# A change to a kernel

A Trainium2 kernel in raw Bass. Each change is traced through the code before it is run; then its result is given, and at the end why.

## The inputs

From the reference program:

~~~python
kernel_name = 'mk_dlrm_tower_d1_rec_r8_974bc6'
~~~

The reference program's inputs, by name, type and shape:

~~~text
dense_ctx: float32 [1024, 16]
ids: int32 [1024, 32]
tbl_0: float32 [125000, 64]
tbl_1: float32 [1000, 64]
tbl_2: float32 [1250, 64]
tbl_3: float32 [1000, 64]
tbl_4: float32 [1250, 64]
tbl_5: float32 [12500, 64]
tbl_6: float32 [1250, 64]
tbl_7: float32 [12500, 64]
tbl_8: float32 [1250, 64]
tbl_9: float32 [1000, 64]
tbl_10: float32 [1000, 64]
tbl_11: float32 [1000, 64]
tbl_12: float32 [1250, 64]
tbl_13: float32 [1250, 64]
tbl_14: float32 [125000, 64]
tbl_15: float32 [125000, 64]
tbl_16: float32 [12500, 64]
tbl_17: float32 [1000, 64]
tbl_18: float32 [12500, 64]
tbl_19: float32 [1000, 64]
tbl_20: float32 [1000, 64]
tbl_21: float32 [1000, 64]
tbl_22: float32 [1000, 64]
tbl_23: float32 [12500, 64]
tbl_24: float32 [12500, 64]
tbl_25: float32 [12500, 64]
tbl_26: float32 [1250, 64]
tbl_27: float32 [1250, 64]
tbl_28: float32 [1000, 64]
tbl_29: float32 [1250, 64]
tbl_30: float32 [1000, 64]
tbl_31: float32 [1250, 64]
W_top1: float32 [544, 512]
b_top1: float32 [512]
W_top2: float32 [512, 256]
b_top2: float32 [256]
W_top3: float32 [256, 1]
L0_rec_kernels: float32 [496, 64, 64]
~~~

## The kernel

This version passes the check below.

~~~python
from contextlib import ExitStack
import concourse.bass as bass
from concourse import mybir
SAMPLES, FEATURES, DIM = 1024, 32, 64
PAIRS = FEATURES * (FEATURES - 1) // 2
DENSE = 16
HIN, H1, H2 = FEATURES + PAIRS + DENSE, 512, 256
ROWS = 128
TILES = SAMPLES // ROWS
GF = 4
GROUPS = FEATURES // GF
GCOLS = GF * DIM
BANK = 512
BANK_PAIRS = BANK // DIM
UNIT_PAIRS = 16
UNIT_COLS = UNIT_PAIRS * DIM
Y_SLOTS = 3
T_SLOTS = 3
XT_SLOTS = 4
BLOCKS = 2
CHUNK_PAIRS = 16
CHUNK_COLS = CHUNK_PAIRS * DIM
CHUNKS = PAIRS // CHUNK_PAIRS
K_SLOTS = 3
K_AHEAD = 8
KB = -(-HIN // 128)
KLAST = HIN - (KB - 1) * 128
DVE_OP, DVE_PAIR = 65, 67
ACT_PAIR, ACT_COPY = 240, 500
ACT_BACKLOG = 300
FOLD_MIN_PAIRS = 12
def first_pair(i):
    return i * (FEATURES - 1) - i * (i - 1) // 2
def plan_units():
    steps = []
    for r in range(GROUPS):
        g = GROUPS - 1 - r
        rows = [i for i in range(GF * g + GF - 1, GF * g - 1, -1) if i < FEATURES - 1]
        units, small = [], []
        def close():
            if small:
                p0 = first_pair(small[-1])
                units.append((p0, sum(FEATURES - 1 - i for i in small),
                              [(i, i + 1, FEATURES - 1 - i, first_pair(i) - p0) for i in reversed(small)]))
                small.clear()
        for i in rows:
            n = FEATURES - 1 - i
            if sum(FEATURES - 1 - k for k in small) + n > UNIT_PAIRS:
                close()
            if n <= UNIT_PAIRS:
                small.append(i)
            else:
                half = (n + 1) // 2
                units.append((first_pair(i), half, [(i, i + 1, half, 0)]))
                units.append((first_pair(i) + half, n - half, [(i, i + 1 + half, n - half, 0)]))
        close()
        steps.append(units)
    return steps
STEPS = plan_units()
UNITS = [(r, unit) for r, step in enumerate(STEPS) for unit in step]
UPT = len(UNITS)
assert UPT % Y_SLOTS == 0 and UPT % T_SLOTS == 0
FIRST_UNIT = [sum(len(s) for s in STEPS[:r]) for r in range(GROUPS)]
FOLDED = [u for u in range(UPT) if u % 2 == 0 and UNITS[u][1][1] >= FOLD_MIN_PAIRS]
FPT = len(FOLDED)
TURN_AT = [(-18, -15), (-12, -9), (-7, -4), (0, 2), (5, 7), (10, 12), (15, 17), (19, 21)]
HIGH_AT = [max(TURN_AT[r][0] - 6, TURN_AT[r - 2][1] - 1 - (UPT if r < 2 else 0)) for r in range(GROUPS)]
LOW_AT = [p + 1 for p in HIGH_AT]
MLP_PLAN = [(("h1", 0), [4]), (("h1", 1), [8])]
MLP_PLAN += [(("l1", n), [12 + 10 * n + b for b in (0, 1, 3, 4, 6)]) for n in range(H1 // 128)]
MLP_PLAN += [(("h0", 0), [52]), (("h0", 1), [56])]
MLP_PLAN += [(("l2", n), [60 + 8 * n + b for b in (0, 1, 3, 4)]) for n in range(H2 // 128)] + [(("l3", 0), [76])]
MLP_PARTS = [part for part, _ in MLP_PLAN if part[0] != "h0"]
MLP_LAST = [(("h1", 0), [4]), (("h1", 1), [8])]
MLP_LAST += [(("l1", n), [12 + 7 * n + b for b in range(KB)]) for n in range(H1 // 128)]
MLP_LAST += [(("l2", n), [41 + 7 * n + b for b in range(H1 // 128)]) for n in range(H2 // 128)] + [(("l3", 0), [55])]
MLP_LAST += [(("h0", 0), [58]), (("h0", 1), [61])]
MLP_LAST += [(("s1", 0), [64 + b for b in range(H1 // 128)]), (("s2", 0), [72, 73]), (("s3", 0), [76]), (("turn", 1), [81])]
SOLO_PARTS = [("s1", 0), ("s2", 0), ("s3", 0), ("turn", 1), ("turn0", 1), ("s1", 1), ("s2", 1), ("s3", 1)]
BLOCK0_UNIT = 1 + max(u for u, (_, (p0, pairs, _)) in enumerate(UNITS) if FEATURES + p0 + pairs > 128)
CHUNK_OF = [(PAIRS - 1 - unit[0]) // CHUNK_PAIRS for _, unit in UNITS]
def is_own(part):
    return part[0] == "h0" or part in SOLO_PARTS
def turns_at(u):
    return [(int(p < 0), r, half) for r, turns in enumerate(TURN_AT) for half, p in enumerate(turns) if p % UPT == u]
def keeps_at(u):
    return (turns_at(0) if u == 0 else []) + (turns_at(u + 1) if u + 1 < UPT else [])
def highs_at(u):
    return [(int(p < 0), r) for r, p in enumerate(HIGH_AT) if p % UPT == u]
def share_out():
    shares, backlog = [], 0
    for u, (_, (_, pairs, segments)) in enumerate(UNITS):
        other = len(highs_at(u)) + len(turns_at(u))
        other += sum(units[-1] % UPT == u for part, units in MLP_PLAN) / 2
        a = pairs + 1
        while True:
            a -= 1
            pair = DVE_PAIR / 2 if u in FOLDED else DVE_PAIR
            dve = DVE_OP * (len(segments) + 1) + DVE_PAIR * pairs + pair * (pairs - a)
            now = backlog + ACT_PAIR * a + ACT_COPY * other - dve
            if now <= ACT_BACKLOG or a == 0:
                break
        backlog = max(now, 0)
        shares.append(min(a, pairs - 1))
    return shares
ACT_PAIRS = share_out()
ACT_SUMS = [sum(1 for a in ACT_PAIRS[:u + 1] if a) for u in range(UPT)]
APT = ACT_SUMS[-1]
def tower_kernel(nc, dense_ctx, ids, tables, W1, b1, W2, b2, W3, K, out):
    f32, f32r, i32 = mybir.dt.float32, mybir.dt.float32r, mybir.dt.int32
    ALU = mybir.AluOpType
    ACT = mybir.ActivationFunctionType
    X_AXIS = mybir.AxisListType.X
    ids_v = ids.rearrange("(t p) f -> t p f", p=ROWS)
    dense_v = dense_ctx.rearrange("(t p) c -> t p c", p=ROWS)
    out_v = out.rearrange("(m k p) o -> m p (k o)", k=2, p=ROWS)
    ctx = ExitStack()
    with ctx:
        def sb(name, shape, dt):
            return ctx.enter_context(nc.sbuf_tensor(name, shape, dt))
        def ps(name, cols):
            return ctx.enter_context(nc.psum_tensor(name, [128, cols], f32))
        def sem(name):
            return ctx.enter_context(nc.semaphore(name))
        k_split = sb("k_split", [128, PAIRS * DIM], f32r)
        x = sb("x", [128, 2, FEATURES * DIM], f32)
        x_hi = sb("x_hi", [128, BLOCKS, GF, 2, DIM], f32r)
        x_lo = sb("x_lo", [128, BLOCKS, GF, 2, DIM], f32r)
        xt = sb("xt", [128, XT_SLOTS, GF, 2, ROWS], f32r)
        prod = sb("prod", [128, T_SLOTS, UNIT_COLS], f32)
        h_in = sb("h_in", [128, 2, HIN], f32)
        scratch = sb("scratch", [128, K_SLOTS * CHUNK_COLS], f32)
        hin_t = scratch[:, 0:KB * 256].rearrange("p (k b) -> p k b", k=KB)
        h1_t = scratch[:, KB * 256:KB * 256 + 4 * 256].rearrange("p (k b) -> p k b", k=4)
        h2_t = scratch[:, KB * 256 + 4 * 256:KB * 256 + 6 * 256].rearrange("p (k b) -> p k b", k=2)
        w1 = sb("w1", [128, KB, H1], f32)
        w2 = sb("w2", [128, H1 // 128, H2], f32)
        w3 = sb("w3", [128, H2 // 128], f32)
        bias1 = sb("bias1", [128, H1 // 128], f32)
        bias2 = sb("bias2", [128, H2 // 128], f32)
        ids_sb = sb("ids_sb", [128, 2, FEATURES], i32)
        ident = sb("ident", [128, 128], f32)
        ident_r = sb("ident_r", [128, 128], f32r)
        y_out = sb("y_out", [128, 2], f32)
        y = [ps(f"y{n}", UNIT_COLS) for n in range(Y_SLOTS)]
        x_bank, mlp_bank = ps("x_bank", BANK), ps("mlp_bank", BANK)
        tail_banks = [mlp_bank[:, 0:ROWS], x_bank[:, 0:ROWS], y[0][:, 0:ROWS], y[1][:, 0:ROWS]]
        turn0_bank = y[2][:, 0:ROWS]
        ident_made = sem("ident_made")
        ident_ready = sem("ident_ready")
        k_in = [sem(f"k_in{n}") for n in range(K_SLOTS)]
        k_hi_done = sem("k_hi_done")
        k_ready = sem("k_ready")
        weights_in = sem("weights_in")
        ids_in = [sem(f"ids_in{n}") for n in range(2)]
        gathered = [[sem(f"gathered{k}_{r}") for r in range(GROUPS)] for k in range(2)]
        x_hi_done = sem("x_hi_done")
        x_lo_done = sem("x_lo_done")
        xt_filled = sem("xt_filled")
        xt_ready = sem("xt_ready")
        y_ready = sem("y_ready")
        prod_done = sem("prod_done")
        dve_summed = sem("dve_summed")
        act_summed = sem("act_summed")
        folded = sem("folded")
        z_done = sem("z_done")
        dense_in = [sem(f"dense_in{n}") for n in range(2)]
        h0_filled = sem("h0_filled")
        h0_drained = sem("h0_drained")
        mlp_filled = sem("mlp_filled")
        mlp_drained = sem("mlp_drained")
        solo_filled = sem("solo_filled")
        solo_drained = sem("solo_drained")
        tail_filled = sem("tail_filled")
        out_done = sem("out_done")
        block = ctx.enter_context(nc.Block())
        def wait(eng, semaphore, value):
            if not isinstance(value, int) or value > 0:
                eng.wait_ge(semaphore, value)
        def filled(m, part):
            if part[0] == "h0":
                return h0_filled, 2 * m + part[1] + 1
            if part in SOLO_PARTS:
                done = SOLO_PARTS[:SOLO_PARTS.index(part) + 1]
                return solo_filled, sum(p != ("s1", 1) for p in done)
            return mlp_filled, m * len(MLP_PARTS) + MLP_PARTS.index(part) + 1
        def drained(m, part):
            semaphore, value = filled(m, part)
            if semaphore is solo_filled:
                return solo_drained, SOLO_PARTS.index(part) + 1
            return (h0_drained if semaphore is h0_filled else mlp_drained), value
        def turned(m, k):
            return filled(m, (f"h{k}", 1))
        def twice(cols):
            return cols.rearrange("b (f k d) -> b f k d", f=GF, k=1).to_broadcast([128, GF, 2, DIM])
        def pairs_of_tiles(eng, body):
            body(0, True, False)
            with eng.Fori(1, TILES // 2 - 1) as m:
                body(m, False, False)
            body(TILES // 2 - 1, False, True)
        @block.sync
        def _(sp):
            for c in range(CHUNKS):
                if c >= K_SLOTS:
                    sp.wait_ge(k_ready, c - K_SLOTS + 1)
                p0 = PAIRS - (c + 1) * CHUNK_PAIRS
                src = K[p0:p0 + CHUNK_PAIRS].rearrange("p d e -> d p e")
                s = c % K_SLOTS
                dst = scratch[0:DIM, s * CHUNK_COLS:(s + 1) * CHUNK_COLS]
                sp.dma_start(dst.rearrange("d (p e) -> d p e", e=DIM), src).then_inc(k_in[s], 16)
            full = (KB - 1) * 128
            sp.dma_start(w1[:, 0:KB - 1, :], W1[0:full].rearrange("(k p) n -> p k n", p=128)).then_inc(weights_in, 16)
            sp.dma_start(w1[0:KLAST, KB - 1, :], W1[full:HIN]).then_inc(weights_in, 16)
            sp.dma_start(w2[:, :, :], W2.rearrange("(k p) n -> p k n", p=128)).then_inc(weights_in, 16)
            sp.dma_start(w3[:, :], W3.rearrange("(k p) o -> p (k o)", p=128), allow_slow_non_contiguous=True).then_inc(weights_in, 16)
            sp.dma_start(bias1[:, :], b1.rearrange("(k p) -> p k", p=128), allow_slow_non_contiguous=True).then_inc(weights_in, 16)
            sp.dma_start(bias2[:, :], b2.rearrange("(k p) -> p k", p=128), allow_slow_non_contiguous=True).then_inc(weights_in, 16)
            def body(m, first, last):
                for k in range(2):
                    if not first:
                        sp.wait_ge(*turned(m - 1, k))
                    sp.dma_start(h_in[:, k, FEATURES + PAIRS:HIN], dense_v[2 * m + k]).then_inc(dense_in[k], 16)
                if not first:
                    store(m - 1)
            def store(m, written=("l3", 0)):
                sp.wait_ge(*drained(m, written))
                sp.dma_start(out_v[m], y_out[:, :], allow_slow_non_contiguous=True).then_inc(out_done, 16)
            pairs_of_tiles(sp, body)
            store(TILES // 2 - 1, ("s3", 1))
            sp.wait_ge(out_done, 16 * (TILES // 2))
        @block.gpsimd
        def _(pool):
            nc.gpsimd.memset(ident[:, :], 0.0).then_inc(ident_made, 1)
            pool.wait_ge(ident_made, 1)
            nc.gpsimd.affine_select(out=ident[:, :], in_=ident[:, :], compare_op=ALU.not_equal, fill=1.0,
                                    base=0, pattern=[[-1, 128]], channel_multiplier=1).then_inc(ident_made, 1)
            def load_ids(t, k):
                pool.dma_start(ids_sb[:, k, :], ids_v[t]).then_inc(ids_in[k], 16)
            def gather(k, r, n):
                f = GF * (GROUPS - 1 - r) + n
                nc.gpsimd.indirect_dma_start(
                    x[:, k, f * DIM:(f + 1) * DIM], None, tables[f],
                    bass.IndirectOffsetOnAxis(ap=ids_sb[:, k, f:f + 1], axis=0)).then_inc(gathered[k][r], 16)
            def low_part(m, k, r):
                q = (2 * m + k) * GROUPS + r
                g = GROUPS - 1 - r
                wait(pool, gathered[k][r], (m + 1) * 16 * GF)
                wait(pool, x_hi_done, q + 1)
                wait(pool, xt_filled, 2 * (q + 1 - BLOCKS))
                nc.gpsimd.tensor_tensor(x_lo[:, r % BLOCKS], twice(x[:, k, g * GCOLS:(g + 1) * GCOLS]),
                                        x_hi[:, r % BLOCKS].bitcast(f32), ALU.subtract).then_inc(x_lo_done, 1)
            def x_free(m2, k2):
                wait(pool, ids_in[k2], (m2 + 1) * 16)
                before = 2 * m2 + k2 - 1
                wait(pool, prod_done, before * UPT)
                wait(pool, z_done, before)
                pool.nop(nofuse=True)
            def fold(t, u):
                wait(pool, prod_done, t * UPT + u + 1)
                pairs = prod[:, u % T_SLOTS, 0:(UNITS[u][1][1] - ACT_PAIRS[u]) * DIM].rearrange("b (p e) -> b p e", e=DIM)
                nc.gpsimd.tensor_tensor(pairs[:, :, 0:DIM // 2], pairs[:, :, 0:DIM // 2], pairs[:, :, DIM // 2:DIM],
                                        ALU.add).then_inc(folded, 1)
            def tile(m, k, m2, k2, more, first, last):
                for u in range(UPT):
                    for r in range(GROUPS):
                        if LOW_AT[r] == u and not (first and r < GROUPS - 1):
                            low_part(m, k, r)
                            if r == GROUPS - 1 and more:
                                load_ids(2 * m + k + 2, k)
                        if LOW_AT[r] + UPT == u and not last:
                            low_part(m2, k2, r)
                    if u == 0 and not last:
                        x_free(m2, k2)
                    if not last:
                        for n in range(u * FEATURES // (UPT - 1), min((u + 1) * FEATURES // (UPT - 1), FEATURES)):
                            gather(k2, n // GF, n % GF)
                    if u in FOLDED and not first:
                        fold(2 * m + k, u)
            load_ids(0, 0)
            load_ids(1, 1)
            pool.wait_ge(ids_in[0], 16)
            for r in range(GROUPS):
                for n in range(GF):
                    gather(0, r, n)
                if r:
                    low_part(0, 0, r - 1)
            def body(m, first, last):
                tile(m, 0, m, 1, not last, first, False)
                tile(m, 1, m + 1, 0, not last, False, last)
            pairs_of_tiles(pool, body)
        @block.tensor
        def _(pe):
            def transpose_x(m, k, r, half):
                q = (2 * m + k) * GROUPS + r
                wait(pe, x_lo_done, q + 1)
                wait(pe, xt_ready, 2 * q + half)
                for f in range(2):
                    for n, part in enumerate((x_hi, x_lo)):
                        place = (2 * f + n) * ROWS
                        last = nc.tensor.matmul(x_bank[:, place:place + ROWS],
                                                part[:, r % BLOCKS, 2 * half + f].rearrange("b k d -> b (k d)"),
                                                ident_r[:, :], start=True, stop=True)
                last.then_inc(xt_filled, 1)
            def make_y(m, k, u, first):
                t = 2 * m + k
                r, (p0, pairs, segments) = UNITS[u]
                if u == FIRST_UNIT[r]:
                    wait(pe, xt_ready, 2 * (t * GROUPS + r + 1))
                if first and k == 0:
                    pe.wait_ge(k_ready, CHUNK_OF[u] + 1)
                wait(pe, prod_done, t * UPT + u + 1 - Y_SLOTS)
                dst = y[u % Y_SLOTS]
                for i, _, count, place in segments:
                    cuts = [place] + [c for c in (BANK_PAIRS,) if place < c < place + count] + [place + count]
                    for part in range(2):
                        for a, b in zip(cuts, cuts[1:]):
                            last = nc.tensor.matmul(
                                dst[:, a * DIM:b * DIM], xt[:, r % XT_SLOTS, i % GF, part, :],
                                k_split[:, (p0 + a) * DIM:(p0 + b) * DIM], start=part == 0, stop=part == 1)
                last.then_inc(y_ready, 1)
            def layer1(dst, k, n, block, start, stop):
                rows = 128 if block < KB - 1 else KLAST
                return nc.tensor.matmul(dst, w1[0:rows, block, n * 128:(n + 1) * 128],
                                        hin_t[0:rows, block, k * ROWS:(k + 1) * ROWS], start=start, stop=stop)
            def mlp_step(m, part, b, before):
                kind, n = part
                last_one = True
                if b == 0 and before:
                    pe.wait_ge(*drained(*before))
                if kind in ("h0", "h1"):
                    k = int(kind[1])
                    if n == 0:
                        t = 2 * m + k
                        wait(pe, dve_summed, (t + 1) * UPT)
                        wait(pe, act_summed, (t + 1) * APT)
                        wait(pe, z_done, t + 1)
                        wait(pe, dense_in[k], (m + 1) * 16)
                    for j in range(KB - 1) if n == 0 else [KB - 1]:
                        cols = slice(j * 128, min((j + 1) * 128, HIN))
                        place = j % (KB - 1) * ROWS
                        done = nc.tensor.transpose(mlp_bank[0:cols.stop - cols.start, place:place + ROWS],
                                                   h_in[:, k, cols], ident[:, :])
                elif kind == "turn":
                    t = 2 * m + 1
                    pe.wait_ge(dve_summed, t * UPT + BLOCK0_UNIT)
                    pe.wait_ge(act_summed, t * APT + ACT_SUMS[BLOCK0_UNIT - 1])
                    pe.wait_ge(dense_in[1], (m + 1) * 16)
                    for j in range(1, KB):
                        cols = slice(j * 128, min((j + 1) * 128, HIN))
                        done = nc.tensor.transpose(mlp_bank[0:cols.stop - cols.start, (j - 1) * ROWS:j * ROWS],
                                                   h_in[:, 1, cols], ident[:, :])
                elif kind == "turn0":
                    pe.wait_ge(dve_summed, (2 * m + 2) * UPT)
                    pe.wait_ge(act_summed, (2 * m + 2) * APT)
                    pe.wait_ge(z_done, 2 * m + 2)
                    done = nc.tensor.transpose(turn0_bank, h_in[:, 1, 0:128], ident[:, :])
                elif kind == "s1":
                    if b == 0:
                        pe.wait_ge(*drained(m, ("h0", 1)))
                    last_one = b == H1 // 128 - 1
                    for block in range(KB):
                        done = layer1(mlp_bank[:, b * ROWS:(b + 1) * ROWS], 0, b, block, block == 0, block == KB - 1)
                elif kind == "s2":
                    k = n
                    if k or b == 0:
                        pe.wait_ge(*drained(m, ("s1", k)))
                    last_one = k or b == H2 // 128 - 1
                    for c in range(H2 // 128) if k else [b]:
                        for j in range(H1 // 128):
                            done = nc.tensor.matmul(mlp_bank[:, c * ROWS:(c + 1) * ROWS], w2[:, j, c * 128:(c + 1) * 128],
                                                    h1_t[:, j, k * ROWS:(k + 1) * ROWS],
                                                    start=j == 0, stop=j == H1 // 128 - 1)
                elif kind == "s3":
                    k = n
                    pe.wait_ge(*drained(m, ("s2", k)))
                    for j in range(H2 // 128):
                        done = nc.tensor.matmul(mlp_bank[:, 0:1], h2_t[:, j, k * ROWS:(k + 1) * ROWS],
                                                w3[:, j:j + 1], start=j == 0, stop=j == H2 // 128 - 1)
                elif kind == "l1":
                    if n == 0 and b == 0:
                        pe.wait_ge(*drained(m, ("h1", 1)))
                    rows = 128 if b < KB - 1 else KLAST
                    last_one = b == KB - 1
                    done = nc.tensor.matmul(mlp_bank[:, 0:256], w1[0:rows, b, n * 128:(n + 1) * 128],
                                            hin_t[0:rows, b, :], start=b == 0, stop=last_one)
                elif kind == "l2":
                    if n == 0 and b == 0:
                        pe.wait_ge(*drained(m, ("l1", H1 // 128 - 1)))
                    last_one = b == H1 // 128 - 1
                    done = nc.tensor.matmul(mlp_bank[:, 0:256], w2[:, b, n * 128:(n + 1) * 128],
                                            h1_t[:, b, :], start=b == 0, stop=last_one)
                else:
                    pe.wait_ge(*drained(m, ("l2", H2 // 128 - 1)))
                    for k in range(2):
                        for j in range(H2 // 128):
                            done = nc.tensor.matmul(mlp_bank[:, k:k + 1], h2_t[:, j, k * ROWS:(k + 1) * ROWS],
                                                    w3[:, j:j + 1], start=j == 0, stop=j == H2 // 128 - 1)
                if last_one:
                    done.then_inc(filled(m, part)[0], 1)
            def body(m, first, last):
                before = None if first else (m - 1, ("h0", 1))
                for k in range(2):
                    for u in range(UPT):
                        for ahead, r, half in turns_at(u):
                            if not (last and k and ahead):
                                transpose_x(m + (k + ahead) // 2, (k + ahead) % 2, r, half)
                        for part, units in MLP_LAST if last else MLP_PLAN:
                            own = is_own(part)
                            if k * UPT + u in units and (own or not first):
                                mlp_step(m if own else m - 1, part, units.index(k * UPT + u), before)
                                if k * UPT + u == units[-1]:
                                    before = (m if own else m - 1, part)
                        make_y(m, k, u, first)
            pe.wait_ge(ident_ready, 1)
            for r in range(3):
                for half in range(2):
                    transpose_x(0, 0, r, half)
            pe.wait_ge(ident_made, 2)
            body(0, True, False)
            pe.wait_ge(weights_in, 6 * 16)
            with pe.Fori(1, TILES // 2 - 1) as m:
                body(m, False, False)
            m = TILES // 2 - 1
            body(m, False, True)
            pe.wait_ge(*drained(m, ("turn", 1)))
            for n, dst in enumerate(tail_banks):
                if n == 1:
                    pe.wait_ge(xt_ready, 2 * TILES * GROUPS)
                if n > 1:
                    pe.wait_ge(prod_done, TILES * UPT - Y_SLOTS + n - 1)
                for block in range(1, KB):
                    layer1(dst, 1, n, block, block == 1, False)
            mlp_step(m, ("turn0", 1), 0, None)
            pe.wait_ge(*drained(m, ("turn0", 1)))
            for n, dst in enumerate(tail_banks):
                layer1(dst, 1, n, 0, False, True).then_inc(tail_filled, 1)
            mlp_step(m, ("s2", 1), 0, (m, ("s1", 1)))
            mlp_step(m, ("s3", 1), 0, (m, ("s2", 1)))
        @block.vector
        def _(dve):
            dve.wait_ge(ident_made, 2)
            nc.vector.tensor_copy(ident_r[:, :], ident[:, :]).then_inc(ident_ready, 1)
            split = [0]
            def split_k(upto):
                while split[0] <= min(upto, CHUNKS - 1):
                    c = split[0]
                    split[0] += 1
                    p0 = PAIRS - (c + 1) * CHUNK_PAIRS
                    cols = slice(p0 * DIM, p0 * DIM + CHUNK_COLS)
                    s = c % K_SLOTS
                    dve.wait_ge(k_hi_done, c + 1)
                    nc.vector.tensor_tensor(k_split[DIM:128, cols], scratch[0:DIM, s * CHUNK_COLS:(s + 1) * CHUNK_COLS],
                                            k_split[0:DIM, cols].bitcast(f32), ALU.subtract).then_inc(k_ready, 1)
            def sum_unit(t, k, u, first):
                p0, pairs, _ = UNITS[u][1]
                mine = pairs - ACT_PAIRS[u]
                dve.wait_ge(prod_done, t * UPT + u + 1)
                width = DIM
                if is_folded(u, first and k == 0):
                    width = DIM // 2
                    dve.wait_ge(folded, (t - 1) * FPT + FOLDED.index(u) + 1)
                nc.vector.tensor_reduce(
                    h_in[:, k, FEATURES + p0:FEATURES + p0 + mine],
                    prod[:, u % T_SLOTS, 0:mine * DIM].rearrange("b (p e) -> b p e", e=DIM)[:, :, 0:width],
                    X_AXIS, ALU.add).then_inc(dve_summed, 1)
            def is_folded(u, first_tile):
                return u in FOLDED and not first_tile
            def body(m, first, last):
                for k in range(2):
                    t = 2 * m + k
                    if not first:
                        dve.wait_ge(*turned(m - 1, k))
                    for u, (r, (p0, pairs, segments)) in enumerate(UNITS):
                        if first and k == 0:
                            split_k(CHUNK_OF[min(u + K_AHEAD, UPT - 1)])
                        if u == FIRST_UNIT[r]:
                            dve.wait_ge(gathered[k][r], (m + 1) * 16 * GF)
                        dve.wait_ge(y_ready, t * UPT + u + 1)
                        before = u - T_SLOTS
                        wait(dve, act_summed, t * APT + ACT_SUMS[before] if before >= 0
                             else (t - 1) * APT + ACT_SUMS[before + UPT])
                        wait(dve, dve_summed, t * UPT + before + 1)
                        for n, (i, j, count, place) in enumerate(segments):
                            cols = slice(place * DIM, (place + count) * DIM)
                            done = nc.vector.tensor_tensor(prod[:, u % T_SLOTS, cols], y[u % Y_SLOTS][:, cols],
                                                           x[:, k, j * DIM:(j + count) * DIM], ALU.mult)
                        done.then_inc(prod_done, 1)
                        if u > 1 and is_folded(u - 2, first and k == 0):
                            sum_unit(t, k, u - 2, first)
                        if u and not is_folded(u - 1, first and k == 0):
                            sum_unit(t, k, u - 1, first)
                    nc.vector.tensor_reduce(h_in[:, k, 0:FEATURES], x[:, k, :].rearrange("b (f e) -> b f e", e=DIM),
                                            X_AXIS, ALU.add).then_inc(z_done, 1)
                    if is_folded(UPT - 2, first and k == 0):
                        sum_unit(t, k, UPT - 2, first)
                    sum_unit(t, k, UPT - 1, first)
            pairs_of_tiles(dve, body)
        @block.scalar
        def _(act):
            split = [0]
            def split_k(upto):
                while split[0] <= min(upto, CHUNKS - 1):
                    c = split[0]
                    split[0] += 1
                    p0 = PAIRS - (c + 1) * CHUNK_PAIRS
                    s = c % K_SLOTS
                    act.wait_ge(k_in[s], (c // K_SLOTS + 1) * 16)
                    nc.scalar.activation(k_split[0:DIM, p0 * DIM:p0 * DIM + CHUNK_COLS],
                                         scratch[0:DIM, s * CHUNK_COLS:(s + 1) * CHUNK_COLS], ACT.Copy)\
                        .then_inc(k_hi_done, 1)
            def high_part(m, k, r):
                q = (2 * m + k) * GROUPS + r
                g = GROUPS - 1 - r
                wait(act, gathered[k][r], (m + 1) * 16 * GF)
                wait(act, xt_filled, 2 * (q + 1 - BLOCKS))
                wait(act, x_lo_done, q + 1 - BLOCKS)
                nc.scalar.activation(x_hi[:, r % BLOCKS], twice(x[:, k, g * GCOLS:(g + 1) * GCOLS]), ACT.Copy)\
                    .then_inc(x_hi_done, 1)
            def keep_x(m, k, r, half):
                wait(act, xt_filled, 2 * ((2 * m + k) * GROUPS + r) + half + 1)
                nc.scalar.activation(xt[:, r % XT_SLOTS, 2 * half:2 * half + 2].rearrange("p f n b -> p (f n b)"),
                                     x_bank[:, :], ACT.Copy).then_inc(xt_ready, 1)
            def sum_unit(m, k, u, first):
                if first and k == 0:
                    split_k(CHUNK_OF[min(u + 2 + K_AHEAD, UPT - 1)])
                if not ACT_PAIRS[u]:
                    return
                p0, pairs, _ = UNITS[u][1]
                act.wait_ge(prod_done, (2 * m + k) * UPT + u + 1)
                for p in range(pairs - ACT_PAIRS[u], pairs):
                    cols = prod[:, u % T_SLOTS, p * DIM:(p + 1) * DIM]
                    done = nc.scalar.activation(cols, cols, ACT.Copy,
                                                accum_out=h_in[:, k, FEATURES + p0 + p:FEATURES + p0 + p + 1])
                done.then_inc(act_summed, 1)
            def mlp_out(m, part):
                kind, n = part
                if part != ("s1", 1):
                    act.wait_ge(*filled(m, part))
                if kind in ("h0", "h1"):
                    cols = slice(int(kind[1]) * ROWS, int(kind[1]) * ROWS + ROWS)
                    if n == 0:
                        done = nc.scalar.activation(hin_t[:, 0:KB - 1, cols],
                                                    mlp_bank[:, :].rearrange("p (b c) -> p b c", b=KB - 1), ACT.Copy)
                    else:
                        done = nc.scalar.activation(hin_t[0:KLAST, KB - 1, cols], mlp_bank[0:KLAST, 0:ROWS], ACT.Copy)
                elif kind == "turn":
                    done = nc.scalar.activation(hin_t[:, 1:KB, ROWS:2 * ROWS],
                                                mlp_bank[:, :].rearrange("p (b c) -> p b c", b=KB - 1), ACT.Copy)
                elif kind == "turn0":
                    done = nc.scalar.activation(hin_t[:, 0, ROWS:2 * ROWS], turn0_bank, ACT.Copy)
                elif kind == "s1":
                    for j in range(H1 // 128):
                        if n:
                            act.wait_ge(tail_filled, j + 1)
                        done = nc.scalar.activation(h1_t[:, j, n * ROWS:(n + 1) * ROWS],
                                                    tail_banks[j] if n else mlp_bank[:, j * ROWS:(j + 1) * ROWS],
                                                    ACT.Relu, bias=bias1[:, j:j + 1])
                elif kind == "s2":
                    for j in range(H2 // 128):
                        done = nc.scalar.activation(h2_t[:, j, n * ROWS:(n + 1) * ROWS],
                                                    mlp_bank[:, j * ROWS:(j + 1) * ROWS], ACT.Relu, bias=bias2[:, j:j + 1])
                elif kind == "s3":
                    if n == 0:
                        act.wait_ge(out_done, m * 16)
                    done = nc.scalar.activation(y_out[:, n:n + 1], mlp_bank[:, 0:1], ACT.Copy)
                elif kind == "l1":
                    done = nc.scalar.activation(h1_t[:, n, :], mlp_bank[:, 0:256], ACT.Relu, bias=bias1[:, n:n + 1])
                elif kind == "l2":
                    done = nc.scalar.activation(h2_t[:, n, :], mlp_bank[:, 0:256], ACT.Relu, bias=bias2[:, n:n + 1])
                else:
                    wait(act, out_done, m * 16)
                    done = nc.scalar.activation(y_out[:, :], mlp_bank[:, 0:2], ACT.Copy)
                done.then_inc(drained(m, part)[0], 1)
            def body(m, first, last):
                for k in range(2):
                    for u in range(UPT):
                        for ahead, r in highs_at(u):
                            if not (last and k and ahead):
                                high_part(m + (k + ahead) // 2, (k + ahead) % 2, r)
                        for ahead, r, half in keeps_at(u):
                            if not (last and k and ahead):
                                keep_x(m + (k + ahead) // 2, (k + ahead) % 2, r, half)
                        for part, units in MLP_LAST if last else MLP_PLAN:
                            own = is_own(part)
                            if units[-1] == k * UPT + u and (own or not first):
                                mlp_out(m if own else m - 1, part)
                        if u == 0 and not first:
                            act.wait_ge(*turned(m - 1, k))
                        sum_unit(m, k, u, first)
            split_k(2)
            high_part(0, 0, 0)
            split_k(4)
            high_part(0, 0, 1)
            keep_x(0, 0, 0, 0)
            keep_x(0, 0, 0, 1)
            split_k(6)
            high_part(0, 0, 2)
            keep_x(0, 0, 1, 0)
            keep_x(0, 0, 1, 1)
            high_part(0, 0, 3)
            keep_x(0, 0, 2, 0)
            keep_x(0, 0, 2, 1)
            high_part(0, 0, 4)
            body(0, True, False)
            act.wait_ge(weights_in, 6 * 16)
            with act.Fori(1, TILES // 2 - 1) as m:
                body(m, False, False)
            m = TILES // 2 - 1
            body(m, False, True)
            for part in SOLO_PARTS[SOLO_PARTS.index(("turn0", 1)):]:
                mlp_out(m, part)
_INS = ["dense_ctx", "ids"] + [f"tbl_{f}" for f in range(32)] + ["W_top1", "b_top1", "W_top2", "b_top2", "W_top3",
                                                                "L0_rec_kernels"]
_OUT = ((1024, 1), "float32")
def kernel(**inputs):
    import numpy as _np
    import concourse.bacc as _bacc
    from concourse import mybir as _mybir
    from concourse.bass_utils import run_bass_kernel_spmd as _run
    nc = _bacc.Bacc("TRN2", target_bir_lowering=False, num_devices=1)
    arrays, args = {}, {}
    for name in _INS:
        a = _np.ascontiguousarray(inputs[name])
        arrays[f"in_{name}_dram"] = a
        args[name] = nc.dram_tensor(f"in_{name}_dram", a.shape, _mybir.dt.from_np(a.dtype), kind="ExternalInput").ap()
    out = nc.dram_tensor("out_0_dram", _OUT[0], _mybir.dt.from_np(_np.dtype(_OUT[1])), kind="ExternalOutput").ap()
    tower_kernel(nc, args["dense_ctx"], args["ids"], [args[f"tbl_{f}"] for f in range(32)], args["W_top1"],
                 args["b_top1"], args["W_top2"], args["b_top2"], args["W_top3"], args["L0_rec_kernels"], out)
    r = _run(nc, [arrays], core_ids=[0])
    return r.results[0]["out_0_dram"]
~~~

## The check

Each version is built for the chip and then run in the instruction-level simulator with its race detector on. The run must end, and the outputs must be finite and agree with the reference within bounds. A version can fail by a data race, a semaphore race, a deadlock, NaN or inf, wrong values, a read of memory that it has not written, or a refusal by the build. The simulator fills memory that was never written with NaN and refuses most reads of bytes that still belong to an earlier tile. The race detector takes semaphore waits and drains, with what follows from them, as order. Queue order serves between TensorE's matmuls and transposes, except in the row-tile case below; on another engine it does not order a compute instruction's write after an earlier compute instruction's read, whatever the distance. It also counts as data races, when nothing orders them, two engines on one PSUM bank and 32-partition quadrant, reads included; two matmuls from different row tiles of one tiling mode into one bank and quadrant; and two Pool instructions in which different Q7 cores both read or both write the same 16 partitions, the cores being counted from each operand's start partition. A wait on an engine's compute instruction covers its earlier compute instructions. Most reads of SBUF or PSUM bytes last written under another tensor's name are refused, padding included.

## Change 1, to the kernel above

~~~diff
--- before.py
+++ after.py
@@ -66,6 +66,10 @@
 TURN_AT = [(-18, -15), (-12, -9), (-7, -4), (0, 2), (5, 7), (10, 12), (15, 17), (19, 21)]
 HIGH_AT = [max(TURN_AT[r][0] - 6, TURN_AT[r - 2][1] - 1 - (UPT if r < 2 else 0)) for r in range(GROUPS)]
 LOW_AT = [p + 1 for p in HIGH_AT]
+FIRST_TURN_AT = [(None, None), (1, 1), (3, 3), (5, 6), (8, 9), (11, 13), (15, 17), (19, 21)]
+FIRST_HIGH_AT = [None, 0, 1, 3, 5, 7, 10, 13]
+FIRST_LOWS_AT = [None, 1, 3, 5]
+FIRST_LOWS = len(FIRST_LOWS_AT)
 MLP_PLAN = [(("h1", 0), [4]), (("h1", 1), [8])]
 MLP_PLAN += [(("l1", n), [12 + 10 * n + b for b in (0, 1, 3, 4, 6)]) for n in range(H1 // 128)]
 MLP_PLAN += [(("h0", 0), [52]), (("h0", 1), [56])]
@@ -81,12 +85,15 @@
 CHUNK_OF = [(PAIRS - 1 - unit[0]) // CHUNK_PAIRS for _, unit in UNITS]
 def is_own(part):
     return part[0] == "h0" or part in SOLO_PARTS
-def turns_at(u):
-    return [(int(p < 0), r, half) for r, turns in enumerate(TURN_AT) for half, p in enumerate(turns) if p % UPT == u]
-def keeps_at(u):
-    return (turns_at(0) if u == 0 else []) + (turns_at(u + 1) if u + 1 < UPT else [])
-def highs_at(u):
-    return [(int(p < 0), r) for r, p in enumerate(HIGH_AT) if p % UPT == u]
+def turns_at(u, first_tile=False):
+    own = FIRST_TURN_AT if first_tile else TURN_AT
+    return [(0, r, half) for r, turns in enumerate(own) for half, p in enumerate(turns) if p == u] + \
+        [(1, r, half) for r, turns in enumerate(TURN_AT) for half, p in enumerate(turns) if p == u - UPT]
+def keeps_at(u, first_tile=False):
+    return (turns_at(0, first_tile) if u == 0 else []) + (turns_at(u + 1, first_tile) if u + 1 < UPT else [])
+def highs_at(u, first_tile=False):
+    own = FIRST_HIGH_AT if first_tile else HIGH_AT
+    return [(0, r) for r, p in enumerate(own) if p == u] + [(1, r) for r, p in enumerate(HIGH_AT) if p == u - UPT]
 def share_out():
     shares, backlog = [], 0
     for u, (_, (_, pairs, segments)) in enumerate(UNITS):
@@ -155,6 +162,7 @@
         ids_in = [sem(f"ids_in{n}") for n in range(2)]
         gathered = [[sem(f"gathered{k}_{r}") for r in range(GROUPS)] for k in range(2)]
         x_hi_done = sem("x_hi_done")
+        first_x_lo_done = sem("first_x_lo_done")
         x_lo_done = sem("x_lo_done")
         xt_filled = sem("xt_filled")
         xt_ready = sem("xt_ready")
@@ -177,6 +185,10 @@
         def wait(eng, semaphore, value):
             if not isinstance(value, int) or value > 0:
                 eng.wait_ge(semaphore, value)
+        def x_lo_of(q):
+            if isinstance(q, int) and q <= FIRST_LOWS:
+                return first_x_lo_done, q
+            return x_lo_done, q - FIRST_LOWS
         def filled(m, part):
             if part[0] == "h0":
                 return h0_filled, 2 * m + part[1] + 1
@@ -200,6 +212,8 @@
             body(TILES // 2 - 1, False, True)
         @block.sync
         def _(sp):
+            for k in range(2):
+                sp.dma_start(ids_sb[:, k, :], ids_v[k]).then_inc(ids_in[k], 16)
             for c in range(CHUNKS):
                 if c >= K_SLOTS:
                     sp.wait_ge(k_ready, c - K_SLOTS + 1)
@@ -220,6 +234,10 @@
                     if not first:
                         sp.wait_ge(*turned(m - 1, k))
                     sp.dma_start(h_in[:, k, FEATURES + PAIRS:HIN], dense_v[2 * m + k]).then_inc(dense_in[k], 16)
+                    if not last:
+                        for r in range(GROUPS):
+                            sp.wait_ge(gathered[k][r], (m + 1) * 16 * GF)
+                        sp.dma_start(ids_sb[:, k, :], ids_v[2 * m + k + 2]).then_inc(ids_in[k], 16)
                 if not first:
                     store(m - 1)
             def store(m, written=("l3", 0)):
@@ -234,8 +252,6 @@
             pool.wait_ge(ident_made, 1)
             nc.gpsimd.affine_select(out=ident[:, :], in_=ident[:, :], compare_op=ALU.not_equal, fill=1.0,
                                     base=0, pattern=[[-1, 128]], channel_multiplier=1).then_inc(ident_made, 1)
-            def load_ids(t, k):
-                pool.dma_start(ids_sb[:, k, :], ids_v[t]).then_inc(ids_in[k], 16)
             def gather(k, r, n):
                 f = GF * (GROUPS - 1 - r) + n
                 nc.gpsimd.indirect_dma_start(
@@ -260,13 +276,11 @@
                 pairs = prod[:, u % T_SLOTS, 0:(UNITS[u][1][1] - ACT_PAIRS[u]) * DIM].rearrange("b (p e) -> b p e", e=DIM)
                 nc.gpsimd.tensor_tensor(pairs[:, :, 0:DIM // 2], pairs[:, :, 0:DIM // 2], pairs[:, :, DIM // 2:DIM],
                                         ALU.add).then_inc(folded, 1)
-            def tile(m, k, m2, k2, more, first, last):
+            def tile(m, k, m2, k2, first, last):
                 for u in range(UPT):
                     for r in range(GROUPS):
                         if LOW_AT[r] == u and not (first and r < GROUPS - 1):
                             low_part(m, k, r)
-                            if r == GROUPS - 1 and more:
-                                load_ids(2 * m + k + 2, k)
                         if LOW_AT[r] + UPT == u and not last:
                             low_part(m2, k2, r)
                     if u == 0 and not last:
@@ -276,23 +290,21 @@
                             gather(k2, n // GF, n % GF)
                     if u in FOLDED and not first:
                         fold(2 * m + k, u)
-            load_ids(0, 0)
-            load_ids(1, 1)
             pool.wait_ge(ids_in[0], 16)
             for r in range(GROUPS):
                 for n in range(GF):
                     gather(0, r, n)
-                if r:
+                if r > FIRST_LOWS:
                     low_part(0, 0, r - 1)
             def body(m, first, last):
-                tile(m, 0, m, 1, not last, first, False)
-                tile(m, 1, m + 1, 0, not last, False, last)
+                tile(m, 0, m, 1, first, False)
+                tile(m, 1, m + 1, 0, False, last)
             pairs_of_tiles(pool, body)
         @block.tensor
         def _(pe):
             def transpose_x(m, k, r, half):
                 q = (2 * m + k) * GROUPS + r
-                wait(pe, x_lo_done, q + 1)
+                wait(pe, *x_lo_of(q + 1))
                 wait(pe, xt_ready, 2 * q + half)
                 for f in range(2):
                     for n, part in enumerate((x_hi, x_lo)):
@@ -401,7 +413,7 @@
                 before = None if first else (m - 1, ("h0", 1))
                 for k in range(2):
                     for u in range(UPT):
-                        for ahead, r, half in turns_at(u):
+                        for ahead, r, half in turns_at(u, first and k == 0):
                             if not (last and k and ahead):
                                 transpose_x(m + (k + ahead) // 2, (k + ahead) % 2, r, half)
                         for part, units in MLP_LAST if last else MLP_PLAN:
@@ -412,9 +424,8 @@
                                     before = (m if own else m - 1, part)
                         make_y(m, k, u, first)
             pe.wait_ge(ident_ready, 1)
-            for r in range(3):
-                for half in range(2):
-                    transpose_x(0, 0, r, half)
+            for half in range(2):
+                transpose_x(0, 0, 0, half)
             pe.wait_ge(ident_made, 2)
             body(0, True, False)
             pe.wait_ge(weights_in, 6 * 16)
@@ -465,6 +476,13 @@
                     X_AXIS, ALU.add).then_inc(dve_summed, 1)
             def is_folded(u, first_tile):
                 return u in FOLDED and not first_tile
+            def first_low(r):
+                g = GROUPS - 1 - r
+                dve.wait_ge(gathered[0][r], 16 * GF)
+                dve.wait_ge(x_hi_done, r + 1)
+                wait(dve, xt_filled, 2 * (r + 1 - BLOCKS))
+                nc.vector.tensor_tensor(x_lo[:, r % BLOCKS], twice(x[:, 0, g * GCOLS:(g + 1) * GCOLS]),
+                                        x_hi[:, r % BLOCKS].bitcast(f32), ALU.subtract).then_inc(first_x_lo_done, 1)
             def body(m, first, last):
                 for k in range(2):
                     t = 2 * m + k
@@ -472,6 +490,8 @@
                         dve.wait_ge(*turned(m - 1, k))
                     for u, (r, (p0, pairs, segments)) in enumerate(UNITS):
                         if first and k == 0:
+                            if u in FIRST_LOWS_AT:
+                                first_low(FIRST_LOWS_AT.index(u))
                             split_k(CHUNK_OF[min(u + K_AHEAD, UPT - 1)])
                         if u == FIRST_UNIT[r]:
                             dve.wait_ge(gathered[k][r], (m + 1) * 16 * GF)
@@ -494,6 +514,8 @@
                     if is_folded(UPT - 2, first and k == 0):
                         sum_unit(t, k, UPT - 2, first)
                     sum_unit(t, k, UPT - 1, first)
+            split_k(3)
+            first_low(0)
             pairs_of_tiles(dve, body)
         @block.scalar
         def _(act):
@@ -513,7 +535,7 @@
                 g = GROUPS - 1 - r
                 wait(act, gathered[k][r], (m + 1) * 16 * GF)
                 wait(act, xt_filled, 2 * (q + 1 - BLOCKS))
-                wait(act, x_lo_done, q + 1 - BLOCKS)
+                wait(act, *x_lo_of(q + 1 - BLOCKS))
                 nc.scalar.activation(x_hi[:, r % BLOCKS], twice(x[:, k, g * GCOLS:(g + 1) * GCOLS]), ACT.Copy)\
                     .then_inc(x_hi_done, 1)
             def keep_x(m, k, r, half):
@@ -574,10 +596,10 @@
             def body(m, first, last):
                 for k in range(2):
                     for u in range(UPT):
-                        for ahead, r in highs_at(u):
+                        for ahead, r in highs_at(u, first and k == 0):
                             if not (last and k and ahead):
                                 high_part(m + (k + ahead) // 2, (k + ahead) % 2, r)
-                        for ahead, r, half in keeps_at(u):
+                        for ahead, r, half in keeps_at(u, first and k == 0):
                             if not (last and k and ahead):
                                 keep_x(m + (k + ahead) // 2, (k + ahead) % 2, r, half)
                         for part, units in MLP_LAST if last else MLP_PLAN:
@@ -587,20 +609,11 @@
                         if u == 0 and not first:
                             act.wait_ge(*turned(m - 1, k))
                         sum_unit(m, k, u, first)
-            split_k(2)
+            split_k(3)
             high_part(0, 0, 0)
-            split_k(4)
-            high_part(0, 0, 1)
+            split_k(5)
             keep_x(0, 0, 0, 0)
             keep_x(0, 0, 0, 1)
-            split_k(6)
-            high_part(0, 0, 2)
-            keep_x(0, 0, 1, 0)
-            keep_x(0, 0, 1, 1)
-            high_part(0, 0, 3)
-            keep_x(0, 0, 2, 0)
-            keep_x(0, 0, 2, 1)
-            high_part(0, 0, 4)
             body(0, True, False)
             act.wait_ge(weights_in, 6 * 16)
             with act.Fori(1, TILES // 2 - 1) as m:
~~~

### Trace

1. Hunks in order.
   - Constants: `FIRST_TURN_AT`, `FIRST_HIGH_AT`, `FIRST_LOWS_AT`, `FIRST_LOWS` = 4.
   - `turns_at`, `keeps_at`, `highs_at`: rewritten with a first-tile schedule.
   - New semaphore `first_x_lo_done` and selector `x_lo_of`.
   - SP: ids loads for both slots at the start, later ids loads in `body` behind `gathered` waits.
   - Pool: `load_ids` and `more` removed; preamble lows start at r=4.
   - PE: `x_lo_of` in `transpose_x`; only r=0 turned before the body.
   - DVE: `first_low` writes `x_lo`; `split_k(3)` and `first_low(0)` precede the body.
   - ACT: `x_lo_of` in `high_part`; shorter preamble.

2. Unit table by hand. Units per step are 1, 2, 4, 4, 7, 8, 8, 8, so UPT = 42 and FIRST_UNIT = 0, 1, 3, 7, 11, 18, 26, 34. HIGH_AT = -24, -18, -13, -6, -1, 4, 9, 13; LOW_AT is one more each. CHUNK_OF for u = 0..18 is 0, 1, 1, 2, 2, 3, 4, 4, 5, 6, 7, 8, 9, 8, 10, 10, 11, 11, 13.

3. Does the rewrite of `turns_at` change other tiles? The old test was `p % UPT == u`. The new one is `p == u` with ahead 0 or `p == u - UPT` with ahead 1, which is equal for p in -42..41. Ahead entries fall at 24..38 (highs 18..41) and own entries lower, so the list order is unchanged. `None == u` is false, so r=0 never repeats. `share_out` uses the defaults, so its shares stay.

4. Is each low part made once? DVE makes q=0..3. The Pool preamble has `if r > FIRST_LOWS: low_part(0, 0, r - 1)`, giving r=5, 6, 7 and lows 4, 5, 6. `tile` with first lets only r=7 through, at u=14. `x_lo_of(5)` gives `x_lo_done` 1, which is low 4; a register q in the `Fori` gives q - 4. The counts match, and each semaphore has one incrementing engine.

5. Slot reuse in `x_lo` and `x_hi`. `first_low(2)` waits `xt_filled` 2, so PE has read r=0 of slot 0. `first_low(3)` waits 4. Pool low 4 overwrites slot 0, last written by DVE: it waits `xt_filled` 6, and PE's r=2 transposes waited `first_x_lo_done` 3, so the cross-engine write pair is ordered. Low 5 waits 8, covering r=3. For `x_hi`, high 4 waits `first_x_lo_done` 3 (low 2 read slot 0) and high 6 waits `x_lo_done` 1 (low 4). No gap.

6. Does the first tile deadlock at its start? SP chunk c ≥ 3 waits `k_ready` c-2. ACT splits 0..3 while DVE `split_k(3)` follows each; chunk 3 needs only DVE's chunk 0. Then ACT does high 0, DVE `first_low(0)`, PE turns r=0. ACT `split_k(5)` needs `k_ready` 3, already 4. DVE at u=0 splits up to CHUNK_OF[8] = 5, which ACT does before `keep_x`. Closed by that equality.

7. u=0 and 1. ACT at u=0 does high 1, then keeps of `turns_at(1)`: `xt_filled` 3 and 4. PE makes y(0), then at u=1 waits `first_x_lo_done` 2. DVE finishes product 0 and runs `first_low(1)` ahead of its u=1 `split_k`. That split wants chunk 6, which ACT produces only after those keeps; since the low comes first, the loop opens. ACT then splits to 7, needing `k_ready` 5; DVE has 6.

8. u=2 to 6. ACT at u=1 does high 2 (`xt_filled` 2, first low 1). At u=2 it keeps r=2 both halves, needing `first_low(2)` at DVE u=3, placed before the split; its `x_hi_done` 3 is there. DVE u=3 wants chunk 8, split by ACT at u=1. High 3 at u=3 waits `xt_filled` 4. The keep at u=4 needs `first_low(3)` at DVE u=5, whose product 4 needs only `act_summed` of unit 1. PE turns r=3 at 5 and 6, before FIRST_UNIT 7. Runs through.

9. Pool now blocks in its preamble; is a gather needed from behind it? Low 4 waits `x_hi_done` 5 (ACT u=5) and `xt_filled` 6 (PE u=3). Group 5 is gathered before that wait, group 6 before low 5, group 7 before low 6. High 5 at u=7 waits `xt_filled` 8 (PE u=6). Low 5 serves PE u=11; low 6 waits high 6 at u=10 and `xt_filled` 10 (PE u=9). High 7 at u=13 waits `xt_filled` 12, filled by PE u=13 before make_y(13). Low 7 comes at Pool u=14 after eleven or so gathers gated by the first `ids_in[1]`. PE wants it at 19. No cycle.

10. `xt` slots: r=4 is kept into slot 0 after `xt_filled` 9, which follows y(0) on PE; r=5 at u=11 is after r=1's last unit 2. `x_bank` alternates through `xt_ready` 2q+half. Both hold.

11. Ids. SP overwrites `ids_sb[:, k, :]` after `gathered[k][r]` ≥ (m+1)·64 for all eight r. That is the full count of four gathers each, and the Trainium skill's DMA page says only the full count means all data landed. Could a later gather fill the count? The next tile's gathers wait `ids_in[k]` ≥ (m+2)·16, which this very load raises, so no. Loads at m=0, 1, 2 reach tiles 2..7; the last m skips.

12. Can the SP order hang? Before body 0 SP finishes the K chunks, which DVE consumes in tile 0, then weights; in body 0 it loads dense 0, then waits for gathers of tile 0, all issued in Pool's preamble. Tile 2's x_free comes in tile 1. Dense 1 precedes the `gathered[1]` wait. At m=1, `turned(0, 1)` fills at u=8 of body 1, and `gathered[1]` 128 needs only ids loaded in body 0. `store(m - 1)` waits for l3 at 76, later than those gathers. ACT's next y_out write waits `out_done` a body later. No cycle.

13. Reuse of `x` by gathers: x_free waits `prod_done` and `z_done`, DVE increments that cover its own `first_low` reads; ACT's high reads precede those through `x_hi_done`.

14. Legality of `first_low`: both inputs are SBUF, start partition 0, fp32 by `bitcast`, float32r output as in DVE's `k_split` subtract; the pattern has three free dimensions. The vector-engine page's quadrant hang does not arise. One more semaphore stays within the 256 on the core, of which some are reserved, and no tile is added.

15. Weighing: no fault was found. The riskiest new access is Pool low 4 overwriting `x_lo` slot 0 that DVE wrote, closed by `wait(pool, xt_filled, 2 * (q + 1 - BLOCKS))`; next is the tight start order, closed by `first_low` before `split_k`. A missed cycle in the first tile is the main remaining risk. The forecast is a pass.

Verdict before the run: it passes the check (chance of passing: 90 in 100).

### Result

The version passed the check.

## Why change 1 passed

A near version deadlocked:

~~~text
DeadlockException: Deadlock detected!
simulate(): machine quiescent with 14 timeline(s) still parked — deadlock:
  Core 0: DVE waits for ACT, ACT waits for PE, PE waits for DVE.
  The program has branches, so an instruction said to be still to come may never run.
  Core 0: DVE is stuck at I-3748 (TensorTensor, kernel.py:463): k_hi_done (Sem105) is 6 and must be >= 7. ACT I-5738 (Activation, kernel.py:530) would add 1, but comes 2 instructions after I-5734, where ACT is stuck; 24 more instructions would add to it.
[cut]
~~~

From that version to this one (the hunks that bear on the fault; 4 others are left out):

~~~diff
--- before.py
+++ after.py
@@ -491,7 +491,7 @@
                     for u, (r, (p0, pairs, segments)) in enumerate(UNITS):
                         if first and k == 0:
-                            split_k(CHUNK_OF[min(u + K_AHEAD, UPT - 1)])
                             if u in FIRST_LOWS_AT:
                                 first_low(FIRST_LOWS_AT.index(u))
+                            split_k(CHUNK_OF[min(u + K_AHEAD, UPT - 1)])
                         if u == FIRST_UNIT[r]:
                             dve.wait_ge(gathered[k][r], (m + 1) * 16 * GF)
~~~

The easiest break is the first tile at DVE u=1. `split_k(CHUNK_OF[min(u + K_AHEAD, UPT - 1)])` there wants `CHUNK_OF[9]` = 6, so `k_hi_done` must reach 7. The last split in ACT's preamble is `split_k(5)`, which makes 6. ACT splits chunk 6 only in `sum_unit` at u=0, behind both `keep_x` calls for r=1, which wait for `xt_filled` 3 and 4. PE fills those at u=1 after `first_x_lo_done` reaches 2, and `first_low(1)` supplies that increment. In this version `first_low(FIRST_LOWS_AT.index(u))` stands before `split_k`, so DVE gives PE its input before it needs ACT.

The near version had the two the other way round. Its message shows DVE at a TensorTensor with `k_hi_done` 6 needing 7, and the cycle DVE, ACT, PE, DVE. The increment at I-5738 lies 2 instructions past I-5734, where ACT is stuck; I-5734 is likely the first r=1 `keep_x`.

The rule comes from the code: an instruction that another engine needs in order to release a wait must precede that wait on its own queue. At u=3 and u=5 the order is not critical: DVE wants chunk 8 at u=3, split by ACT at u=1 ahead of the r=2 keeps at u=2, and nothing new at u=5, where `CHUNK_OF[13]` is 8 and DVE has already split chunk 9 at u=4.

On a chip. No chip run of this version is shown, and a pass in the simulator leaves that open.

The trace in hindsight. Step 7 decided it: it found the chunk 6 wait and closed it by the position of `first_low`, the very line the near version had misplaced.

Step 8 is false in "needs only `act_summed` of unit 1": product 4 also waits for `y_ready` 5 and `dve_summed` 2, and stands behind the split of chunk 9.

Step 9 is false in "eleven or so gathers": 14·32//41 gives ten before u=14.

Step 12 is false in "needs only ids loaded in body 0": `x_free(1, 1)` also waits for `prod_done` 84 and `z_done` 2.

None of these changes a verdict. The pass settles the doubts about the Pool preamble, the ids loads on SP and the `x_lo` handover in the simulator.

To carry over. When work is moved onto an engine that also waits for another engine's look-ahead product, check at each unit that whatever releases the other engine stands before that wait on the same queue. Count how far the other engine's look-ahead has gone at that point.
